# A change to a kernel

A Trainium2 kernel in Tile for eight cores. Each change is traced through the code before it is run; then its result is given, and at the end why.

## The inputs

From the reference program:

~~~python
kernel_name = 'mk_decoder_postln_d1_seqx_r4_3d5645'
~~~

The reference program's inputs, by name, type and shape, before any split over the cores:

~~~text
x: bfloat16 [8, 512, 256]
ctx_768: bfloat16 [8, 512, 192]
L0_attn_Wq: bfloat16 [256, 512]
L0_attn_Wk: bfloat16 [256, 512]
L0_attn_Wv: bfloat16 [256, 512]
L0_attn_Wo: bfloat16 [512, 256]
L0_attn_bo: bfloat16 [256]
L0_xattn_Wq: bfloat16 [256, 256]
L0_xattn_Wk: bfloat16 [192, 256]
L0_xattn_Wv: bfloat16 [192, 256]
L0_xattn_Wo: bfloat16 [256, 256]
L0_xattn_bo: bfloat16 [256]
L0_ffn_U1: bfloat16 [256, 64]
L0_ffn_V1: bfloat16 [64, 1024]
L0_ffn_b1: bfloat16 [1024]
L0_ffn_U2: bfloat16 [1024, 64]
L0_ffn_V2: bfloat16 [64, 256]
L0_ffn_b2: bfloat16 [256]
~~~

## The kernel

This version passes the check below.

~~~python
import concourse.bass as bass
import concourse.tile as tile
from concourse import mybir
from concourse.libnrt import PhysicalAddress, get_dma_mask_from_physical, logical_to_physical_core_id
from concourse.masks import make_identity
BF = mybir.dt.bfloat16
F32 = mybir.dt.float32
ACT = mybir.ActivationFunctionType
ALU = mybir.AluOpType
AX = mybir.AxisListType
ENG = mybir.EngineType
SYNC = mybir.DependencyInfo(mybir.DependencyClass.Sync, mybir.DependencyReason.DATA)
SPOT = {1: 2, 2: 3}
BODY = (ENG.PE, ENG.Activation, ENG.DVE, ENG.Pool, ENG.SP)
def input_shard_spec():
    b = ("core_a", "core_b", "hbm")
    return {"x": (b, None, None), "ctx_768": (b, None, None)}
def kernel(tc, ins, outs):
    nc = tc.nc
    out = outs[0]
    mm = nc.tensor.matmul
    with (
        tc.tile_pool(name="w", bufs=1) as wp,
        tc.tile_pool(name="s", bufs=2) as sp,
        tc.tile_pool(name="ps", bufs=1, space=bass.MemoryType.PSUM) as ps,
    ):
        def W(shape, name, dt=BF):
            return wp.tile(shape, dt, name=name)
        def S(shape, name, dt=BF, bufs=2):
            return sp.tile(shape, dt, name=name, bufs=bufs)
        five = ps.tile([128, 5, 512], F32, name="five")
        turn = [0]
        past, writer, reader = [], {}, {}
        tracked = [True]
        def touch(op, banks, write, also=()):
            if not tracked[0]:
                return
            ins = op.ins
            keep = [o for o, bs, w in past if (w or write) and not bs.isdisjoint(banks)] + [o.ins for o in also]
            for e in (ENG.PE, ENG.Activation, ENG.DVE):
                if e != ins.engine:
                    tc.declare_no_dep(ins, group=f"five {e}", keep=[o for o in keep if o.engine == e], reason="other bank")
            need = {}
            for b in banks:
                for o in (reader.get(b), None if write else writer.get(b)):
                    if o is not None:
                        need[o.name] = o
                if write:
                    writer[b] = ins
                    reader.pop(b, None)
                else:
                    reader[b] = ins
            for name in (n for n, o in need.items() if o.engine != ins.engine):
                tc.add_manual_dep(ins, name, SYNC, reason="same bank")
            tc.add_to_no_dep_group(f"five {ins.engine}", ins)
            past.append((ins, frozenset(banks), write))
        def big():
            turn[0] ^= 2
            return five[:, turn[0]:turn[0] + 2, :]
        def mid(shape, name, dt=F32):
            return ps.tile(shape, dt, name=name, tag="mid", bufs=3)
        ones = W([128, 128], "ones")
        nc.vector.memset(ones[:], 1.0)
        wide = ones[:].unsqueeze(1).to_broadcast([128, 4, 128])
        sel = W([128, 2], "sel")
        nc.vector.memset(sel[:], 0.0)
        nc.vector.memset(sel[0:64, 0:1], 1.0)
        nc.vector.memset(sel[64:128, 1:2], 1.0)
        zrow = W([1, 128], "zrow")
        nc.vector.memset(zrow[:], 0.0)
        ct = W([128, 4, 128], "ct")
        nc.vector.memset(ct[:], 0.0)
        pTs = [W([65, 128], f"pT{i}") for i in range(4)]
        qss = [W([65, 128], f"qs{i}") for i in range(4)]
        for b in pTs + qss:
            nc.vector.memset(b[64:65, :], 1.0)
        every = [W([128, 8, 256], f"every{t}") for t in range(4)]
        y3 = [W([128, 256], f"y3_{t}") for t in range(4)]
        xn = W([128, 4, 256], "xn")
        nc.sync.dma_start(out=xn[:], in_=ins["x"][0].rearrange("(t p) d -> p t d", p=128))
        def load(name, shape, rearr, eng, **kw):
            t = W(shape, name)
            eng.dma_start(out=t[:], in_=ins[name].rearrange(rearr, **kw))
            return t
        wk = load("L0_attn_Wk", [128, 2, 512], "(c p) h -> p c h", nc.sync, p=128)
        wv = load("L0_attn_Wv", [128, 2, 512], "(c p) h -> p c h", nc.sync, p=128)
        wq = load("L0_attn_Wq", [128, 2, 512], "(c p) h -> p c h", nc.sync, p=128)
        cn = W([128, 4, 192], "cn")
        nc.sync.dma_start(out=cn[:], in_=ins["ctx_768"][0].rearrange("(p t) d -> p t d", p=128))
        xwk = load("L0_xattn_Wk", [96, 2, 256], "(c p) h -> p c h", nc.sync, p=96)
        wo = load("L0_attn_Wo", [128, 4, 256], "(c p) h -> p c h", nc.sync, p=128)
        xwv = load("L0_xattn_Wv", [96, 2, 256], "(c p) h -> p c h", nc.sync, p=96)
        xwq = load("L0_xattn_Wq", [128, 2, 256], "(c p) h -> p c h", nc.sync, p=128)
        bo = W([128, 2, 256], "bo")
        nc.sync.dma_start(out=bo[:, 0, :], in_=ins["L0_attn_bo"][None, :].to_broadcast([128, 256]))
        nc.sync.dma_start(out=bo[:, 1, :], in_=ins["L0_xattn_bo"][None, :].to_broadcast([128, 256]))
        ident = W([128, 128], "ident")
        make_identity(nc, ident[:])
        ident = ident[:]
        mhalf = W([128, 1], "mhalf", F32)
        scr = W([128, 1], "scr", F32)
        nc.gpsimd.memset(mhalf[:], -0.5)
        nc.gpsimd.memset(scr[:], 1.0)
        nc.gpsimd.tensor_tensor(scr[:], scr[:], mhalf[:], ALU.pow)
        va = W([128, 4, 16, 17], "va")
        nc.gpsimd.memset(va[:], 1.0)
        u1 = W([128, 2, 128], "u1")
        nc.gpsimd.memset(u1[:], 0.0)
        u2 = W([128, 8, 128], "u2")
        nc.gpsimd.memset(u2[:], 0.0)
        xb = W([128, 4, 256], "xb", F32)
        nc.gpsimd.tensor_tensor(xb[:], xn[:], bo[:, 0:1, :].to_broadcast([128, 4, 256]), ALU.add)
        xwo = load("L0_xattn_Wo", [128, 2, 256], "(c p) h -> p c h", nc.gpsimd, p=128)
        nc.gpsimd.dma_start(out=u1[:, :, 0:64], in_=ins["L0_ffn_U1"].rearrange("(c p) h -> p c h", p=128))
        nc.gpsimd.dma_start(out=u2[:, :, 0:64], in_=ins["L0_ffn_U2"].rearrange("(c p) h -> p c h", p=128))
        v1 = W([65, 1024], "v1")
        nc.gpsimd.dma_start(out=v1[0:64, :], in_=ins["L0_ffn_V1"][:, :])
        nc.gpsimd.dma_start(out=v1[64:65, :], in_=ins["L0_ffn_b1"][None, :])
        v2 = W([65, 256], "v2")
        nc.gpsimd.dma_start(out=v2[0:64, :], in_=ins["L0_ffn_V2"][:, :])
        nc.gpsimd.dma_start(out=v2[64:65, :], in_=ins["L0_ffn_b2"][None, :])
        with tc.collective(replica_groups=[list(range(8))], shared_outs=[e[:] for e in every], sems=4) as cc:
            def send(ts):
                for arm in tc.SwitchCoreId([ENG.Pool, ENG.SP], n=128):
                    rank = arm.logical % 8
                    root = logical_to_physical_core_id(arm.logical - rank)
                    pa = PhysicalAddress.from_phys(root)
                    mask = get_dma_mask_from_physical(arm.pa.phys, root)
                    for t in ts:
                        cc.remote_dma(
                            every[t][:, rank, :], y3[t][:], remote_sem=cc.sems[t],
                            pid=pa.pnc, routing_id=pa.rid, dma_engine_mask=mask,
                        )
                    if rank == 0:
                        senders = [logical_to_physical_core_id(arm.logical + r) for r in range(8)]
                        total = sum(get_dma_mask_from_physical(p, root).bit_count() for p in senders)
                        for t in ts:
                            cc.wait_inc(cc.sems[t], total, acquire=[every[t][:]])
                            nc.sync.dma_start(
                                out=out[:, t * 128:(t + 1) * 128, :].rearrange("r p d -> p r d"), in_=every[t][:]
                            )
            with tc.manual_schedule(engines={ENG.PE, ENG.Activation, ENG.DVE, ENG.Pool}):
                def idle(n):
                    for _ in range(n):
                        p = mid([128, 4, 128], "warm")
                        mm(p[:], ones[:], wide, start=True, stop=True)
                idle(6)
                masks = W([128, 8], "masks", F32)
                nc.vector.tensor_reduce(masks[:], ident.rearrange("p (h d) -> p h d", h=8), AX.X, ALU.add)
                maskb = W([128, 8], "maskb")
                nc.vector.tensor_copy(maskb[:], masks[:])
                xT = W([128, 2, 512], "xT")
                expk = W([128, 4, 512], "expk")
                eq = W([128, 4, 512], "eq")
                v = W([128, 4, 512], "v")
                for t in range(4):
                    p = mid([128, 2, 128], "xTp", BF)
                    for c in range(2):
                        nc.tensor.transpose(p[:, c, :], xn[:, t, c * 128:(c + 1) * 128], ident)
                    dst = xT[:, :, t * 128:(t + 1) * 128]
                    if t % 2:
                        nc.scalar.copy(dst, p[:])
                    else:
                        nc.vector.tensor_copy(dst, p[:])
                for t in range(4):
                    p = mid([128, 512], "kp")
                    for c in range(2):
                        mm(p[:], xT[:, c, t * 128:(t + 1) * 128], wk[:, c, :], start=c == 0, stop=c == 1)
                    nc.scalar.activation(expk[:, t, :], p[:], ACT.Exp)
                for tt in range(2):
                    p = big()
                    b0 = turn[0]
                    for i in range(2):
                        t = 2 * tt + i
                        for c in range(2):
                            touch(mm(p[:, i, :], xT[:, c, t * 128:(t + 1) * 128], wv[:, c, :], start=c == 0, stop=c == 1), {b0 + i}, True)
                    touch(nc.vector.tensor_copy(v[:, 2 * tt, :], p[:, 0, :]), {b0}, False)
                    touch(nc.scalar.copy(v[:, 2 * tt + 1, :], p[:, 1, :]), {b0 + 1}, False)
                rk = W([128, 4], "rk", F32)
                def key_sums():
                    ksp = mid([128, 4], "ksp")
                    for j in range(4):
                        for t in range(4):
                            mm(ksp[:, j:j + 1], expk[:, t, j * 128:(j + 1) * 128], ones[:, 0:1], start=t == 0, stop=t == 3)
                    nc.vector.tensor_scalar(rk[:], ksp[:], 8.0, None, ALU.mult)
                    nc.vector.reciprocal(rk[:], rk[:])
                p = mid([128, 4, 128], "qp")
                for j in range(4):
                    for c in range(2):
                        mm(p[:, j, :], wq[:, c, j * 128:(j + 1) * 128], xT[:, c, 0:128], start=c == 0, stop=c == 1)
                nc.scalar.activation(eq[:, :, 0:128], p[:], ACT.Exp)
                def later_queries(p, b0, j):
                    for c in range(2):
                        touch(mm(p[:, j % 2, 0:384], wq[:, c, j * 128:(j + 1) * 128], xT[:, c, 128:512], start=c == 0, stop=c == 1), {b0 + j % 2}, True)
                def later_exp(p, b0, j):
                    touch(nc.scalar.activation(eq[:, j - 1:j + 1, 128:512], p[:, :, 0:384], ACT.Exp), {b0, b0 + 1}, False)
                zr = W([128, 4, 8, 1], "zr")
                def contexts():
                    ctp = mid([128, 4, 128], "ctp")
                    for j in range(4):
                        for t in range(4):
                            sl = expk[:, t, j * 128:(j + 1) * 128]
                            mm(ctp[:, j, :], v[:, t, j * 128:(j + 1) * 128], sl, start=t == 0, stop=t == 3)
                    upper = nc.vector.tensor_copy(ct[0:64, :, 0:64], ctp[0:64, :, 0:64])
                    lower = nc.scalar.copy(ct[64:128, :, 64:128], ctp[64:128, :, 64:128])
                    if tracked[0]:
                        tc.declare_no_dep(lower.ins, upper.ins, reason="other partitions")
                    return upper
                def query_sums():
                    zp = mid([128, 4, 8], "zp")
                    query_sums_mm(zp, 0, 1)
                    invert(zp, 0, 1)
                def later_sums():
                    zp = mid([128, 4, 8], "zp")
                    query_sums_mm(zp, 1, 4)
                    invert(zp, 1, 4)
                def query_sums_mm(zp, t0, t1):
                    for t in range(t0, t1):
                        for j in range(4):
                            mm(zp[:, t, 2 * j:2 * j + 2], eq[:, j, t * 128:(t + 1) * 128], sel[:], start=True, stop=True)
                def invert(zp, t0, t1):
                    with nc.allow_low_precision("bf16 normaliser"):
                        nc.vector.reciprocal(zr[:, t0:t1].rearrange("p t h o -> p t (h o)"), zp[:, t0:t1])
                upper = contexts()
                query_sums()
                key_sums()
                qn = W([128, 4, 4, 128], "qn")
                zb = {t: W([128, 8, 64], f"zb{t}") for t in range(2, 4)}
                def broadcast(t):
                    nc.gpsimd.tensor_copy(zb[t][:], zr[:, t].to_broadcast([128, 8, 64]))
                def queries_wide(t):
                    p = mid([128, 4, 128], "rp")
                    for j in range(4):
                        mm(p[:, j, :], zb[t][:, 2 * j:2 * j + 2, :].rearrange("p h d -> p (h d)"), ident, start=True, stop=True)
                    return p
                def queries_mm(t):
                    p = mid([128, 4, 128], "rp")
                    for h in range(8):
                        half = slice(64 * (h % 2), 64 * (h % 2) + 64)
                        mm(p[half, h // 2, :], zr[:, t, h, :].to_broadcast([128, 64]), ident, start=True, stop=True)
                    return p
                def queries(t, p):
                    nc.vector.tensor_tensor(qn[:, t], eq[:, :, t * 128:(t + 1) * 128], p[:], ALU.mult)
                cT = W([96, 2, 512], "cT")
                kT = [W([128, 512], f"kT{c}") for c in range(2)]
                kz = [[W([128, 512], f"kz{g}_{c}") for c in range(2)] for g in range(8)]
                def keys(p, c):
                    for d in range(2):
                        touch(mm(p[:, c, :], xwk[:, d, c * 128:(c + 1) * 128], cT[:, d, :], start=d == 0, stop=d == 1), {turn[0] + c}, True)
                    touch(nc.scalar.copy(kT[c][:], p[:, c, :]), {turn[0] + c}, False)
                def spread(pair, c):
                    for g in (2 * pair, 2 * pair + 1):
                        nc.vector.tensor_scalar(kz[g][c][:], kT[c][:], masks[:, g:g + 1], None, ALU.mult)
                def values_mm(t):
                    p = mid([128, 16, 16], "vxp")
                    for d in range(2):
                        mm(p[:].rearrange("p h d -> p (h d)"), cT[:, d, t * 128:(t + 1) * 128], xwv[:, d, :], start=d == 0, stop=d == 1)
                    nc.scalar.copy(va[:, t, :, 0:16], p[:])
                def stats(yp, banks=None):
                    return stats2(stats1(yp, banks))
                def stats1(yp, banks=None):
                    st = S([128, 6], "st", F32, 3)
                    o = nc.vector.bn_stats(st[:], yp)
                    if banks:
                        touch(o, banks, False)
                    return st
                def stats2(st):
                    mv = S([128, 2], "mv", F32, 5)
                    nc.vector.bn_aggr(mv[:], st[:])
                    rs = S([128, 1], "rs", F32, 5)
                    ve = S([128, 1], "ve", F32, 3)
                    nc.vector.tensor_scalar(ve[:], mv[:, 1:2], 1e-5, None, ALU.add)
                    nc.gpsimd.tensor_tensor(rs[:], ve[:], mhalf[:], ALU.pow)
                    return mv, rs
                def norm(dst, yp, mv, rs, banks=None):
                    o = nc.vector.tensor_scalar(dst, yp, mv[:, 0:1], rs[:], ALU.subtract, ALU.mult)
                    if banks:
                        touch(o, banks, False)
                def transpose256(dst, src):
                    p = mid([128, 2, 128], "tp", BF)
                    for c in range(2):
                        nc.tensor.transpose(p[:, c, :], src[:, c * 128:(c + 1) * 128], ident)
                    nc.vector.tensor_copy(dst, p[:])
                x1T = W([128, 4, 2, 128], "x1T")
                qT = W([128, 2, 512], "qT")
                cws = [W([128, 256], f"cw{j}") for j in range(4)]
                scaled = []
                y1s, mvs, x1s, x1b = {}, {}, {}, {}
                def residual1():
                    yp = five[:, 4, 0:256]
                    touch(mm(yp, ones[0:1, :], bo[0:1, 0, :], start=True, stop=False), {4}, True)
                    for c in range(2):
                        touch(mm(yp[:, c * 128:(c + 1) * 128], xT[:, c, 0:128], ident, start=False, stop=False), {4}, True)
                    y1s[0] = yp
                def attend_mm(t, js=range(4)):
                    if t and js[0] == 0:
                        y1s[t] = mid([128, 256], "yp")[:]
                    for j in js:
                        o = mm(y1s[t], qn[:, t, j, :], cws[j][:], start=t > 0 and j == 0, stop=j == 3)
                        if not t:
                            touch(o, {4}, True, scaled)
                def attend_sum(t):
                    if t:
                        yp = y1s[t]
                        y1s[t] = S([128, 256], "y1", F32, 4)[:]
                        nc.vector.tensor_tensor(y1s[t], yp, xb[:, t, :], ALU.add)
                    mvs[t] = stats1(y1s[t], None if t else {4})
                def attend_var(t):
                    mvs[t] = stats2(mvs[t])
                def attend(t):
                    attend_mm(t)
                    attend_sum(t)
                    attend_var(t)
                def attend_norm(t):
                    x1s[t] = S([128, 256], "x1", BF, 4)
                    norm(x1s[t][:], y1s[t], *mvs[t], None if t else {4})
                    x1b[t] = S([128, 256], "x1b", F32, 4)
                    nc.gpsimd.tensor_tensor(x1b[t][:], x1s[t][:], bo[:, 1, :], ALU.add)
                def prefix(t):
                    transpose256(x1T[:, t], x1s[t][:])
                    yield 2
                    p = mid([128, 2, 128], "qTp")
                    for c in range(2):
                        for d in range(2):
                            mm(p[:, c, :], xwq[:, d, c * 128:(c + 1) * 128], x1T[:, t, d, :], start=d == 0, stop=d == 1)
                    nc.vector.tensor_copy(qT[:, :, t * 128:(t + 1) * 128], p[:])
                    yield 1
                ops = {}
                def score(i, b, shift=None):
                    t, s = divmod(i, 8)
                    c, pair = divmod(s, 4)
                    p = five[:, (2 * i + b) % 5, :]
                    if shift is not None:
                        rows = shift[:].unsqueeze(1).to_broadcast([16, 4, 128])
                        mm(p.rearrange("p (m n) -> p m n", m=4), pick[:, 2 * s + b, :], rows, start=True, stop=False)
                    for mc in range(4):
                        ms = slice(mc * 128, (mc + 1) * 128)
                        o = mm(p[:, ms], kz[2 * pair + b][c][:, ms], qT[:, c, t * 128:(t + 1) * 128], start=shift is None, stop=shift is None or mc == 3)
                        touch(o, {(2 * i + b) % 5}, True)
                def expo(i):
                    P = S([128, 2, 512], "P", BF, 4)
                    lo = min(2 * i % 5, (2 * i + 1) % 5)
                    src = five[:, 0:5:4, :] if 2 * i % 5 == 4 else five[:, lo:lo + 2, :]
                    touch(nc.scalar.activation(P[:], src, ACT.Exp, scale=0.25), {2 * i % 5, (2 * i + 1) % 5}, False)
                    return P
                def weigh(i, P):
                    t, s = divmod(i, 8)
                    if s == 0:
                        ops[t] = mid([128, 16, 17], "op")
                    for b in range(2):
                        h = 2 * s + b
                        k = 1 - b if 2 * i % 5 == 4 else b
                        for mc in range(4):
                            mm(ops[t][:, h, :], P[:, k, mc * 128:(mc + 1) * 128], va[:, mc, h, :], start=mc == 0, stop=mc == 3)
                gs = [W([128, 1024], f"g{t}") for t in range(4)]
                x2s = [W([128, 256], f"x2_{t}") for t in range(4)]
                x2Ts = [W([128, 2, 128], f"x2T{t}") for t in range(4)]
                q2s, y3s = {}, {}
                def weighted(t):
                    rec = S([128, 16, 1], "rec", F32)
                    nc.vector.reciprocal(rec[:], ops[t][:, :, 16:17])
                    on = S([128, 256], "on")
                    nc.vector.tensor_tensor(on[:].rearrange("p (h d) -> p h d", h=16), ops[t][:, :, 0:16], rec[:].to_broadcast([128, 16, 16]), ALU.mult)
                    return on
                def suffix(t):
                    on = weighted(t)
                    yield 3
                    oT = S([128, 2, 128], "oT")
                    transpose256(oT[:], on[:])
                    yield 2
                    yp = mid([128, 256], "y2p")
                    for c in range(2):
                        mm(yp[:], oT[:, c, :], xwo[:, c, :], start=c == 0, stop=c == 1)
                    y2 = S([128, 256], "y2", F32)
                    nc.vector.tensor_tensor(y2[:], yp[:], x1b[t][:], ALU.add)
                    st = stats1(y2[:])
                    yield 2
                    st = stats2(st)
                    yield 2
                    norm(x2s[t][:], y2[:], *st)
                    yield 4
                    transpose256(x2Ts[t][:], x2s[t][:])
                    yield 2
                    lower(t)
                def lower(t):
                    pp = mid([128, 128], "pp")
                    for c in range(2):
                        mm(pp[:], u1[:, c, :], x2Ts[t][:, c, :], start=c == 0, stop=c == 1)
                    nc.vector.tensor_copy(pTs[t][0:64, :], pp[0:64, :])
                def gated_mm(t, b):
                    for f in range(8):
                        k = b + f // 4
                        dst = five[:, k, (f % 4) * 128:(f % 4 + 1) * 128]
                        touch(mm(dst, v1[:, f * 128:(f + 1) * 128], pTs[t][:], start=True, stop=True), {k}, True)
                def gate(t, b, n=2):
                    src = five[:, b:b + n, :]
                    lo = (b % 2) * 512 if n == 1 else 0
                    dst = gs[t][:, lo:lo + 512 * n].rearrange("p (k f) -> p k f", k=n)
                    touch(nc.scalar.activation(dst, src, ACT.Gelu_apprx_tanh), set(range(b, b + n)), False)
                y2p = five[:, 4, 0:256]
                def residual2():
                    touch(mm(y2p, ones[0:1, :], bo[0:1, 1, :], start=True, stop=False), {4}, True)
                    for c in range(2):
                        touch(mm(y2p[:, c * 128:(c + 1) * 128], x1T[:, 3, c, :], ident, start=False, stop=False), {4}, True)
                def narrow_mm(t, fs):
                    for f in fs:
                        mm(q2s[t][:], u2[:, f, :], gs[t][:, f * 128:(f + 1) * 128], start=f == 0, stop=f == 7)
                def narrow(t):
                    q2s[t] = mid([128, 128], "fq")
                    narrow_mm(t, range(8))
                def residual3(t):
                    yp = five[:, SPOT[t], 0:256] if t in SPOT else mid([128, 256], "y3p")[:]
                    o = [mm(yp, zrow[:], bo[0:1, 1, :], start=True, stop=False)]
                    for c in range(2):
                        o.append(mm(yp[:, c * 128:(c + 1) * 128], x2Ts[t][:, c, :], ident, start=False, stop=False))
                    if t in SPOT:
                        for k in o:
                            touch(k, {SPOT[t]}, True)
                    y3s[t] = yp
                def widen(t):
                    o = mm(y3s[t], qss[t][:], v2[:], start=False, stop=True)
                    if t in SPOT:
                        touch(o, {SPOT[t]}, True)
                def last_stats(ts):
                    st = [S([128, 6], "st", F32, 3) for t in ts]
                    mv = [S([128, 2], "mv", F32, 5) for t in ts]
                    ve = [S([128, 1], "ve", F32, 3) for t in ts]
                    for k, t in enumerate(ts):
                        o = nc.vector.bn_stats(st[k][:], y3s[t])
                        if t in SPOT:
                            touch(o, {SPOT[t]}, False)
                    for k, t in enumerate(ts):
                        nc.vector.bn_aggr(mv[k][:], st[k][:])
                    for k, t in enumerate(ts):
                        nc.vector.tensor_scalar(ve[k][:], mv[k][:, 1:2], 1e-5, None, ALU.add)
                        rs = S([128, 1], "rs", F32, 5)
                        nc.gpsimd.tensor_tensor(rs[:], ve[k][:], mhalf[:], ALU.pow)
                        mvs[t] = mv[k], rs
                def finish(t):
                    norm(y3[t][:], y3s[t], *mvs[t], {SPOT[t]} if t in SPOT else None)
                chk = W([128, 128], "chk", F32)
                ok = W([128, 164], "ok")
                bad = W([1, 1], "bad", mybir.dt.int32)
                top = W([128, 36], "top")
                ksq = [W([128, 512], f"ksq{c}") for c in range(2)]
                def check_keys():
                    p = mid([128, 8, 8], "kk")
                    for c in range(2):
                        for m in range(4):
                            mm(p[:, 4 * c + m, :], ksq[c][:, m * 128:(m + 1) * 128], maskb[:], start=True, stop=True)
                    nc.vector.tensor_copy(chk[:, 0:64], p[:].rearrange("p a b -> p (a b)"))
                qsqs = [W([128, 2, 128], f"qsq{t}") for t in range(4)]
                def squares(src, dst):
                    for a, b in zip(src, dst):
                        nc.gpsimd.tensor_tensor(b[:], a[:], a[:], ALU.mult)
                def square_queries(t):
                    sl = qT[:, :, t * 128:(t + 1) * 128]
                    nc.gpsimd.tensor_tensor(qsqs[t][:], sl, sl, ALU.mult)
                def check_queries(ts):
                    p = mid([128, 3, 2, 8], "qq")
                    for k, t in enumerate(ts):
                        for c in range(2):
                            mm(p[:, k, c, :], qsqs[t][:, c, :], maskb[:], start=True, stop=True)
                    n = len(ts)
                    dst = chk[:, 64 + 16 * ts[0]:64 + 16 * (ts[0] + n)]
                    nc.vector.tensor_copy(dst, p[:, 0:n].rearrange("p k a b -> p (k a b)"))
                def check_sums():
                    for val, a, n in ((rk[:], 0, 4), (zr[:].rearrange("p t h o -> p (t h o)"), 4, 32)):
                        nc.gpsimd.tensor_scalar(top[:, a:a + n], val, 1e25, None, ALU.is_le)
                        nc.gpsimd.tensor_scalar(ok[:, a:a + n], val, 1e-30, None, ALU.is_ge)
                    nc.gpsimd.tensor_tensor(ok[:, 0:36], ok[:, 0:36], top[:], ALU.mult)
                def check_all():
                    nc.gpsimd.tensor_scalar(ok[:, 36:164], chk[:], 289.0, None, ALU.is_le)
                def verdict():
                    p = mid([128, 164], "cnt")
                    mm(p[:], ones[:], ok[:], start=True, stop=True)
                    cnt = W([1, 1], "cnt", F32)
                    nc.vector.tensor_reduce(cnt[:], p[0:1, :], AX.X, ALU.add)
                    nc.vector.tensor_scalar(bad[:], cnt[:], 128 * 164 - 0.5, None, ALU.is_lt)
                pick = W([16, 16, 128], "pick")
                pick2 = W([8, 8, 64], "pick2")
                nkT = W([4, 128], "nkT")
                nkB = W([4, 4, 128], "nkB")
                nqT = W([8, 512], "nqT")
                def negT(dst, mx, n):
                    neg = S([128, 16], "neg")
                    nc.vector.tensor_scalar(neg[:, 0:n], mx, -1.0, None, ALU.mult)
                    p = mid([16, 128], "negp", BF)
                    nc.tensor.transpose(p[0:n, :], neg[:, 0:n], ident)
                    nc.vector.tensor_copy(dst, p[0:n, :])
                def shifted():
                    nc.vector.tensor_copy(pick[:], ident[0:16, 0:16].unsqueeze(2).to_broadcast([16, 16, 128]))
                    nc.vector.tensor_copy(pick2[:], ident[0:8, 0:8].unsqueeze(2).to_broadcast([8, 8, 64]))
                    kmx = S([128, 4], "kmx", F32)
                    for j in range(4):
                        p = mid([128, 512], "kp")
                        for c in range(2):
                            mm(p[:], wk[:, c, j * 128:(j + 1) * 128], xT[:, c, :], start=c == 0, stop=c == 1)
                        nc.vector.tensor_reduce(kmx[:, j:j + 1], p[:], AX.X, ALU.max)
                    negT(nkT[:], kmx[:], 4)
                    diag = ident[0:4, 0:4].unsqueeze(2).to_broadcast([4, 4, 128])
                    nc.vector.tensor_tensor(nkB[:], nkT[:].unsqueeze(1).to_broadcast([4, 4, 128]), diag, ALU.mult)
                    for t in range(4):
                        ts = slice(t * 128, (t + 1) * 128)
                        p = mid([128, 512], "kp")
                        mm(p[:], ones[0:4, :], nkB[:].rearrange("k j p -> k (j p)"), start=True, stop=False)
                        for c in range(2):
                            mm(p[:], xT[:, c, ts], wk[:, c, :], start=False, stop=c == 1)
                        nc.scalar.activation(expk[:, t, :], p[:], ACT.Exp)
                        p = mid([128, 512], "qp")
                        for c in range(2):
                            mm(p[:], xT[:, c, ts], wq[:, c, :], start=c == 0, stop=c == 1)
                        qmx = S([128, 8], "qmx", F32)
                        nc.vector.tensor_reduce(qmx[:], p[:].rearrange("p (h d) -> p h d", h=8), AX.X, ALU.max)
                        negT(nqT[:, ts], qmx[:], 8)
                    for j in range(4):
                        p = mid([128, 512], "qp")
                        mm(p[:], pick2[:, 2 * j:2 * j + 2, :].rearrange("p h d -> p (h d)"), nqT[:], start=True, stop=False)
                        for c in range(2):
                            mm(p[:], wq[:, c, j * 128:(j + 1) * 128], xT[:, c, :], start=False, stop=c == 1)
                        nc.scalar.activation(eq[:, j, :], p[:], ACT.Exp)
                    key_sums()
                    contexts()
                    query_sums()
                    later_sums()
                    for j in range(4):
                        p = mid([128, 256], "cwp")
                        mm(p[:], ct[:, j, :], wo[:, j, :], start=True, stop=True)
                        nc.vector.tensor_scalar(cws[j][:], p[:], rk[:, j:j + 1], None, ALU.mult)
                    residual1()
                    for t in range(4):
                        queries(t, queries_mm(t))
                        attend(t)
                        attend_norm(t)
                        for _ in prefix(t):
                            pass
                        smx = S([128, 16], "smx", F32)
                        for s in range(8):
                            c, pair = divmod(s, 4)
                            p = big()
                            for b in range(2):
                                mm(p[:, b, :], qT[:, c, t * 128:(t + 1) * 128], kz[2 * pair + b][c][:], start=True, stop=True)
                            nc.vector.tensor_reduce(smx[:, 2 * s:2 * s + 2], p, AX.X, ALU.max)
                        shift = S([16, 128], "shift")
                        negT(shift[:], smx[:], 16)
                        for i in range(8 * t, 8 * t + 8):
                            for b in range(2):
                                score(i, b, shift)
                            weigh(i, expo(i))
                        if t < 3:
                            for _ in suffix(t):
                                pass
                work = []
                clock = [0]
                def advance():
                    for item in reversed(list(work)):
                        if item[1] <= clock[0]:
                            n = next(item[0], None)
                            if n is None:
                                work.remove(item)
                            else:
                                item[1] = clock[0] + n
                    clock[0] += 1
                p = big()
                b0 = turn[0]
                p01 = big()
                b01 = turn[0]
                later_queries(p01, b01, 0)
                p3 = mid([128, 256], "cwp3")
                for j in range(4):
                    dst = p3[:] if j == 3 else p[:, j // 2, (j % 2) * 256:(j % 2 + 1) * 256]
                    o = mm(dst, ct[:, j, :], wo[:, j, :], start=True, stop=True)
                    tc.add_manual_dep(o.ins, upper.ins.name, SYNC, reason="both halves")
                    if j < 3:
                        touch(o, {b0 + j // 2}, True)
                r0 = queries_mm(0)
                residual1()
                later_queries(p01, b01, 1)
                for j in range(3):
                    scaled.append(nc.scalar.mul(cws[j][:], p[:, j // 2, (j % 2) * 256:(j % 2 + 1) * 256], rk[:, j:j + 1]))
                    touch(scaled[-1], {b0 + j // 2}, False)
                nc.vector.tensor_scalar(cws[3][:], p3[:], rk[:, 3:4], None, ALU.mult)
                queries(0, r0)
                later_exp(p01, b01, 1)
                attend_mm(0)
                attend_sum(0)
                attend_var(0)
                pt = mid([96, 2, 512], "cTp", BF)
                for c in range(2):
                    for t in range(4):
                        nc.tensor.transpose(pt[:, c, t * 128:(t + 1) * 128], cn[:, t, c * 96:(c + 1) * 96], ident)
                for c in range(2):
                    nc.scalar.copy(cT[:, c, :], pt[:, c, :])
                p23 = big()
                b23 = turn[0]
                for j in range(2, 4):
                    later_queries(p23, b23, j)
                later_exp(p23, b23, 3)
                attend_norm(0)
                pre = prefix(0)
                pk = big()
                keys(pk, 0)
                next(pre)
                keys(pk, 1)
                next(pre)
                spread(0, 0)
                for t in range(4):
                    values_mm(t)
                for b in range(2):
                    score(0, b)
                later_sums()
                broadcast(2)
                squares(kT, ksq)
                broadcast(3)
                spread(1, 0)
                r1 = queries_mm(1)
                spread(2, 0)
                queries(1, r1)
                for b in range(2):
                    score(1, b)
                spread(3, 0)
                score(2, 0)
                flag, early = [], []
                steps = {
                    0: lambda: (attend_mm(1), spread(0, 1), attend_sum(1)),
                    1: lambda: (attend_var(1), spread(1, 1), attend_norm(1)),
                    2: lambda: (spread(2, 1), work.append([prefix(1), clock[0]])),
                    3: lambda: (spread(3, 1), early.append(queries_wide(2))),
                    4: lambda: (queries(2, early[0]), check_keys()),
                    5: lambda: attend_mm(2, range(2)),
                    6: lambda: (attend_mm(2, range(2, 4)), attend_sum(2)),
                    7: lambda: attend_var(2),
                    9: lambda: attend_norm(2),
                    10: lambda: work.append([prefix(2), clock[0]]),
                    8: lambda: queries(3, queries_wide(3)),
                    12: lambda: attend_mm(3, range(2)),
                    13: lambda: (attend_mm(3, range(2, 4)), attend_sum(3), square_queries(0)),
                    15: lambda: (attend_var(3), square_queries(1)),
                    17: lambda: (attend_norm(3), square_queries(2)),
                    18: lambda: (work.append([prefix(3), clock[0]]), check_sums()),
                    20: lambda: (check_queries([0, 1, 2]), square_queries(3)),
                    22: lambda: (check_queries([3]), check_all()),
                    24: lambda: verdict(),
                    27: lambda: flag.append(nc.values_load(bad[0:1, 0:1], engines=BODY, min_val=0, max_val=1)),
                }
                for i in range(32):
                    t, s = divmod(i, 8)
                    P = expo(i)
                    if i + 2 < 32:
                        score(i + 2, 1)
                    if i + 3 < 32:
                        score(i + 3, 0)
                    if i in steps:
                        steps[i]()
                    if i == 30:
                        residual2()
                        idle(1)
                    if i == 31:
                        gated_mm(0, 0)
                    advance()
                    weigh(i, P)
                    if s == 7 and t < 3:
                        g = suffix(t)
                        work.append([g, clock[0] + next(g)])
                    advance()
                def tail(on, redo):
                    if redo:
                        gated_mm(0, 0)
                        residual2()
                    gate(0, 0)
                    cc.rebase()
                    gated_mm(1, 2)
                    gate(1, 2)
                    idle(1)
                    oT = S([128, 2, 128], "oT")
                    transpose256(oT[:], on[:])
                    residual3(0)
                    for c in range(2):
                        touch(mm(y2p, oT[:, c, :], xwo[:, c, :], start=False, stop=c == 1), {4}, True)
                    st = stats(y2p, {4})
                    narrow(0)
                    nc.scalar.copy(qss[0][0:64, :], q2s[0][0:64, :])
                    gated_mm(2, 0)
                    gate(2, 0)
                    residual3(1)
                    widen(0)
                    narrow(1)
                    nc.scalar.copy(qss[1][0:64, :], q2s[1][0:64, :])
                    norm(x2s[3][:], y2p, *st, {4})
                    st0 = stats1(y3s[0])
                    transpose256(x2Ts[3][:], x2s[3][:])
                    mvs[0] = stats2(st0)
                    widen(1)
                    lower(3)
                    narrow(2)
                    nc.scalar.copy(qss[2][0:64, :], q2s[2][0:64, :])
                    st1 = stats1(y3s[1], {SPOT[1]})
                    finish(0)
                    send([0])
                    gated_mm(3, 0)
                    gate(3, 0, 1)
                    gate(3, 1, 1)
                    residual3(2)
                    widen(2)
                    mvs[1] = stats2(st1)
                    st2 = stats1(y3s[2], {SPOT[2]})
                    q2s[3] = mid([128, 128], "fq")
                    narrow_mm(3, range(8))
                    mvs[2] = stats2(st2)
                    finish(1)
                    residual3(3)
                    nc.scalar.copy(qss[3][0:64, :], q2s[3][0:64, :])
                    shift2 = S([128, 1], "shift2", F32)
                    mean, rs = mvs[2]
                    nc.gpsimd.tensor_scalar(shift2[:], mean[:, 0:1], rs[:], -1.0, ALU.mult, ALU.mult)
                    touch(nc.scalar.activation(y3[2][:], y3s[2], ACT.Identity, scale=rs[:], bias=shift2[:]), {SPOT[2]}, False)
                    send([1, 2])
                    widen(3)
                    last_stats([3])
                    finish(3)
                    send([3])
                assert not work
                on = weighted(3)
                with tc.If(flag[0] == 1, preferred_fallthrough_block=False) as safe:
                    tracked[0] = False
                    mm(y2p, zrow[:], bo[0:1, 1, :], start=False, stop=True)
                    shifted()
                    tail(weighted(3), True)
                    tracked[0] = True
                with safe.Else():
                    tail(on, False)
~~~

## The check

Each version is built for the chip and then run in the instruction-level simulator with its race detector on. The run must end, and the outputs must be finite and agree with the reference within bounds. A version can fail by a data race, a semaphore race, a deadlock, NaN or inf, wrong values, a read of memory that it has not written, or a refusal by the build. The simulator fills memory that was never written with NaN and refuses most reads of bytes that still belong to an earlier tile. Tile gives a tile its slot at its first write; tiles of one tag take their slots in the order in which the code first writes them, while other ready work may be reordered; a deadlock over slots is found when the kernel is built. The race detector takes semaphore waits and drains, with what follows from them, as order. Queue order serves between TensorE's matmuls and transposes, except in the row-tile case below; on another engine it does not order a compute instruction's write after an earlier compute instruction's read, whatever the distance. It also counts as data races, when nothing orders them, two engines on one PSUM bank and 32-partition quadrant, reads included; two matmuls from different row tiles of one tiling mode into one bank and quadrant; and two Pool instructions in which different Q7 cores both read or both write the same 16 partitions, the cores being counted from each operand's start partition. A wait on an engine's compute instruction covers its earlier compute instructions. Most reads of SBUF or PSUM bytes last written under another tensor's name are refused, padding included.

## Change 1, to the kernel above

~~~diff
--- before.py
+++ after.py
@@ -213,6 +213,8 @@
                 def later_sums():
                     zp = mid([128, 4, 8], "zp")
                     query_sums_mm(zp, 1, 4)
+                    return zp
+                def later_invert(zp):
                     invert(zp, 1, 4)
                 def query_sums_mm(zp, t0, t1):
                     for t in range(t0, t1):
@@ -522,7 +524,7 @@
                     key_sums()
                     contexts()
                     query_sums()
-                    later_sums()
+                    later_invert(later_sums())
                     for j in range(4):
                         p = mid([128, 256], "cwp")
                         mm(p[:], ct[:, j, :], wo[:, j, :], start=True, stop=True)
@@ -585,45 +587,47 @@
                 attend_mm(0)
                 attend_sum(0)
                 attend_var(0)
-                pt = mid([96, 2, 512], "cTp", BF)
-                for c in range(2):
-                    for t in range(4):
-                        nc.tensor.transpose(pt[:, c, t * 128:(t + 1) * 128], cn[:, t, c * 96:(c + 1) * 96], ident)
-                for c in range(2):
-                    nc.scalar.copy(cT[:, c, :], pt[:, c, :])
                 p23 = big()
                 b23 = turn[0]
                 for j in range(2, 4):
                     later_queries(p23, b23, j)
                 later_exp(p23, b23, 3)
+                pt = mid([96, 2, 512], "cTp", BF)
+                for c in range(2):
+                    for t in range(4):
+                        nc.tensor.transpose(pt[:, c, t * 128:(t + 1) * 128], cn[:, t, c * 96:(c + 1) * 96], ident)
+                o = nc.scalar.copy(cT[:, 0, :], pt[:, 0, :])
+                tc.declare_no_dep(nc.vector.tensor_copy(cT[:, 1, :], pt[:, 1, :]).ins, o.ins, reason="other columns")
+                later_sums_mm = later_sums()
                 attend_norm(0)
+                later_invert(later_sums_mm)
                 pre = prefix(0)
                 pk = big()
                 keys(pk, 0)
                 next(pre)
                 keys(pk, 1)
                 next(pre)
+                r1 = queries_mm(1)
                 spread(0, 0)
                 for t in range(4):
                     values_mm(t)
+                queries(1, r1)
                 for b in range(2):
                     score(0, b)
-                later_sums()
                 broadcast(2)
                 squares(kT, ksq)
                 broadcast(3)
                 spread(1, 0)
-                r1 = queries_mm(1)
                 spread(2, 0)
-                queries(1, r1)
+                spread(3, 0)
                 for b in range(2):
                     score(1, b)
-                spread(3, 0)
+                attend_mm(1)
                 score(2, 0)
                 flag, early = [], []
                 steps = {
-                    0: lambda: (attend_mm(1), spread(0, 1), attend_sum(1)),
-                    1: lambda: (attend_var(1), spread(1, 1), attend_norm(1)),
+                    0: lambda: (attend_sum(1), spread(0, 1), attend_var(1)),
+                    1: lambda: (spread(1, 1), attend_norm(1)),
                     2: lambda: (spread(2, 1), work.append([prefix(1), clock[0]])),
                     3: lambda: (spread(3, 1), early.append(queries_wide(2))),
                     4: lambda: (queries(2, early[0]), check_keys()),
~~~

### Trace

1. The diff, hunk by hunk.
 - `later_sums` now returns `zp` after its matmuls. The reciprocal moves to a new `later_invert(zp)`. Touches a `mid` tile, and `zr[:, 1:4]`.
 - In `shifted`, the call becomes `later_invert(later_sums())`.
 - The `cTp` block moves below `later_exp(p23, b23, 3)`. Its two ScalarE copies become one ScalarE copy of `pt[:, 0, :]` and one VectorE copy of `pt[:, 1, :]`, with a `declare_no_dep` between them. Touches `pt` (tag `mid`) and `cT`.
 - `later_sums()` moves before `attend_norm(0)`, and the inversion after it.
 - `r1 = queries_mm(1)` and `queries(1, r1)` move around `values_mm`. `spread(3, 0)` moves before score 1.
 - `attend_mm(1)` moves before `score(2, 0)`. `attend_sum(1)` and `attend_var(1)` move into step 0.

2. New names. `later_invert` calls `invert`, defined a few lines below it in the same enclosing function, and no call occurs before that definition has run. `later_sums_mm` holds the tile returned. The name `o` at this level is rebound, but the inner functions that use `o` assign their own local one. In `shifted`, the pair gives the same two calls in the same order as before. Nothing is lost there.

3. Does the moved `later_sums` read `eq` too early? `query_sums_mm(zp, 1, 4)` reads `eq[:, j, 128:512]` for j 0..3. The writers are `later_exp(p01, b01, 1)` (j 0 and 1) and `later_exp(p23, b23, 3)` (j 2 and 3), both written earlier in the code. The tracked write-then-read on `eq` gives TensorE a wait on ScalarE. `zr[:, 1:4]` is then written by `later_invert`, ahead of `queries_mm(1)`, `broadcast(2)` and `broadcast(3)`. The reads of `zr` therefore come after their writer.

4. `mid` slots, three of them, in order of first write: `rp` (r0), `cwp3`, `cTp`, `zp`, `tp`, `qTp`, `rp` (r1), four `vxp`, `yp`.
 - `zp` needs r0 or `cwp3` to be released. Their readers on VectorE (`queries(0, r0)` and the `cws[3]` scale) stand before the cT copy, so they complete.
 - `tp` needs the next slot. `zp` is read by `later_invert`, which precedes the `tp` copy on VectorE and needs nothing from `tp`.
 - r1 is live across the `vxp` tiles. If the third `vxp` had to take the slot of r1, TensorE would wait on `queries(1, r1)` on VectorE. The VectorE work before it is `spread(0, 0)`, needing `kT[0]`, and `queries(1, r1)` itself, needing the r1 matmuls that are already issued. No instruction there waits on a `vxp` matmul, so no cycle forms.
 - `yp` for t = 1 is written before `score(2, 0)` and read by `attend_sum(1)` in step 0. `weigh(0, P)` takes `op` after that, with other slots free. No circular wait appears.

5. The inputs of `attend_mm(1)` in its new place: `qn[:, 1]` from `queries(1, r1)`, `cws[0..3]` from before. Both are written earlier. It writes only a `mid` tile, so `touch` is rightly skipped for t = 1. `attend_var(1)` uses `mvs[1]` from `attend_sum(1)` in the same tuple, and `attend_norm(1)` follows one step later. The data are present.

6. Now the split copy. `pt = mid([96, 2, 512], "cTp", BF)` holds 2 × 512 × 2 bytes = 2048 bytes per partition. A PSUM bank is 2 KiB per partition, so the whole tile is exactly one bank. Column block c = 0 is bytes 0–1023 and c = 1 is bytes 1024–2047 of the same bank. Both copies cover partitions 0–95, that is quadrants 0, 1 and 2.

 The two accesses are:
 `o = nc.scalar.copy(cT[:, 0, :], pt[:, 0, :])`
 `nc.vector.tensor_copy(cT[:, 1, :], pt[:, 1, :])`
 ScalarE and VectorE read one bank in the same three quadrants. The Trainium skill's PSUM page states that any two different engines on one bank × quadrant collide, reads against reads included, and that disjoint columns do not help. The check counts the same pair as a data race.

7. Is there an order between the two anyway? The builder would normally serialise a same-bank pair of two engines, which is the dependency that `tc.declare_no_dep(..., o.ins, reason="other columns")` takes away. The call has the same form as in `contexts`, where it removes the edge between `upper` and `lower`. There the operands are `ctp[0:64]` and `ctp[64:128]`, in different quadrants, so the removal is sound. In the new code the quadrants are identical, so the analogy does not carry over.

 Indirect order, VectorE after ScalarE: the VectorE copy waits on the TensorE transposes. Those transposes depend on `cn`, `ident` and an older slot's release. None depends on the ScalarE copy, which itself waits on those transposes. The VectorE instructions before the copy (`attend_sum(0)`, `attend_var(0)`) read bank 4 of `five` and small SBUF tiles, and so predate the ScalarE copy.

 Indirect order, ScalarE after VectorE: the instruction before the ScalarE copy is `later_exp(p23, b23, 3)`, which waits on TensorE's matmuls. The ScalarE copy needs nothing from the VectorE copy. Neither direction closes.

8. Could some tracking other than the removed edge order them? `touch` concerns only `five`. No `add_manual_dep` names either copy. The destinations `cT[:, 0, :]` and `cT[:, 1, :]` are disjoint SBUF columns, and the edge between the two instructions is the one declared away. The join comes later, where `keys(pk, 0)` reads both halves of `cT` on TensorE. That orders TensorE after both copies and says nothing between the copies. Both are released by the last transpose, so an actual overlap is also likely, with ScalarE possibly still busy on the preceding exponential.

9. Remaining places. The VectorE copy has a bf16 PSUM source at a 1024-byte offset and an SBUF destination, both element-aligned, so the operands are legal. `spread(3, 0)` moved earlier reads `kT[0]` and `masks`, both written. `score(1, b)` uses pair 0 and `kz[2]`, `kz[3]` from `spread(1, 0)`, still ahead of it. `score(0, b)` uses `kz[0]` and `kz[1]` from `spread(0, 0)`. These stand.

10. Weighing: the moved reads, the slots and the new operands hold up. The unordered pair on `pt` does not: one bank, quadrants 0 to 2, two engines, its only ordering edge declared away, and no path through TensorE. This holds on every schedule, since the detector goes by order and not by timing. The values themselves would likely agree in a simulator, so the first report should be the PSUM bank conflict between the ScalarE copy and the VectorE copy out of `cTp`.

Verdict before the run: it fails with a data race (chance of passing: 4 in 100).

### Result

The version failed with a data race.

~~~text
concourse.bass_interp.WorkerRaceCondition: Worker process crashed during simulation: 1 (exit code 1), 2 (exit code 1), 3 (exit code 1), 4 (exit code 1), 5 (exit code 1), 6 (exit code 1), 7 (exit code 1), 8 (exit code 1)
Worker 1 raised bass_rust.PsumBankConflict: PSUM bank conflict (core 0): Activation READ(cTp_411) and the earlier DVE READ(cTp_411) both use PSUM bank 7, partitions 0-31, and nothing orders them: the earlier instruction is DVE instruction #30 and engine Activation is only synchronized with DVE instructions through #26. Two engines may not access one 2048-byte PSUM bank within the same 32-partition quadrant at the same time, reads included and whether or not their bytes overlap (here partitions 0-95 on DVE and 0-95 on Activation): the bank is one single-ported RAM per partition and the hardware [cut]
Prior Instruction I-421 : DVE TensorCopy wait:S[PE_88]>=109 out=[dt.bfloat16@cT_315_set+512:[[1024, 96], [1, 512]]] in=[dt.bfloat16@cTp_411_set+512:[[1024, 96], [1, 512]]]  update:S[DVE_88]++1 layer=timed_kernel
Current Instruction I-420 : ACT TensorCopy wait:S[PE_88]>=109 out=[dt.bfloat16@cT_315_set:[[1024, 96], [1, 512]]] in=[dt.bfloat16@cTp_411_set:[[1024, 96], [1, 512]]]  update:S[Activation_88]++1 layer=timed_kernel
Prior Instruction Traceback:
File "kernel.py", line 600, in kernel
tc.declare_no_dep(nc.vector.tensor_copy(cT[:, 1, :], pt[:, 1, :]).ins, o.ins, reason="other columns")
~~~

## Trying a fix

Steps 6 and 7 found this: Activation I-420 and DVE I-421 read `cTp_411` in bank 7, partitions 0-95; Activation is synchronized with DVE only through #26, not #30. One tile per `c` supplies separate banks and keeps the parallel split.

~~~diff
--- before.py
+++ after.py
@@ -593,10 +593,10 @@
                     later_queries(p23, b23, j)
                 later_exp(p23, b23, 3)
-                pt = mid([96, 2, 512], "cTp", BF)
+                pt = [mid([96, 512], "cTp", BF) for _ in range(2)]
                 for c in range(2):
                     for t in range(4):
-                        nc.tensor.transpose(pt[:, c, t * 128:(t + 1) * 128], cn[:, t, c * 96:(c + 1) * 96], ident)
-                o = nc.scalar.copy(cT[:, 0, :], pt[:, 0, :])
-                tc.declare_no_dep(nc.vector.tensor_copy(cT[:, 1, :], pt[:, 1, :]).ins, o.ins, reason="other columns")
+                        nc.tensor.transpose(pt[c][:, t * 128:(t + 1) * 128], cn[:, t, c * 96:(c + 1) * 96], ident)
+                nc.scalar.copy(cT[:, 0, :], pt[0][:])
+                nc.vector.tensor_copy(cT[:, 1, :], pt[1][:])
                 later_sums_mm = later_sums()
                 attend_norm(0)
~~~

Two live `mid` tiles hold different banks, so the copies no longer meet in PSUM, and their `cT` columns are disjoint. No dependency is declared away. The block now takes two of three slots: the second waits for `queries(0, r0)`, `zp` for the `cws[3]` scale, both earlier on VectorE, so no cycle is expected. The remaining risk is the shifted slot rotation or a second fault in the moved work that the first report hid. Chance of passing: 86 in 100.

The patched version passed the check.

The pass confirms that the pair was the fault, and no second one appears; the patched version was not run on a chip. This cures it: the reads use different banks, both engines keep their copy, and no edge is declared away. The price is a second `mid` slot in that block. The forecast's slot pairing is unproven: `cwp3` is written first and the `cws[3]` scale precedes `queries(0, r0)`, so the second tile likely takes the slot of `cwp3`.

## Why change 1 failed

The rule comes from the Trainium skill's PSUM page: two engines may not use one bank in one quadrant unordered, reads included. Before the change both copies ran on ScalarE, so one engine read the tile. `contexts` may drop its edge because its copies use different quadrants. A chip would be harmed too when the reads overlap: the page measured such reads as colliding, with mostly wrong data, disjoint columns included.

The trace in hindsight. The trace's verdict was right, and by the true cause: steps 6 and 7 decided it, and the message bears out step 8's finding that no other tracking ordered the pair.

Step 4 is false in "in order of first write: `rp` (r0), `cwp3`": the `cwp3` matmul stands before `r0 = queries_mm(0)`, so `cwp3` is first. Its no-deadlock finding survives, since the build produced a program that ran. Step 9 is false in "`score(1, b)` uses pair 0": `divmod(1, 4)` gives c = 0, pair 1; the `kz[2]`, `kz[3]` it names are right. Step 1 is false in saying that `attend_sum(1)` moves into step 0: it already stood there, and only moves ahead of `spread(0, 1)`; nothing in the verdict rests on it.

The trace named no second fault, and the patched version showed none.

To carry over. When a PSUM evacuation is split between ScalarE and VectorE and their dependency is declared away, check that the two reads use different banks, share no 32-partition quadrant, or are ordered by some other path; disjoint columns of one bank are not enough.
